# A change to a kernel

A Trainium2 kernel in raw Bass. Each change is traced through the code before it is run; then its result is given, and at the end why.

## The inputs

From the reference program:

~~~python
kernel_name = 'mk_seq_preln_d2_jaxref_r8_9a6016'
~~~

The reference program's inputs, by name, type and shape:

~~~text
L0_attn_x: float32 [16, 256, 128]
L0_attn_Wq: float32 [8, 8]
L0_attn_Wk: float32 [8, 8]
L0_attn_Wv: float32 [8, 8]
L0_attn_Wu: float32 [128, 128]
L0_attn_bu: float32 [128]
L0_ffn_gate_weight: float32 [8, 128]
L0_ffn_w1: float32 [8, 512, 128]
L0_ffn_b1: float32 [8, 512]
L0_ffn_w2: float32 [8, 128, 512]
L0_ffn_b2: float32 [8, 128]
L1_attn_Wq: float32 [128, 128]
L1_attn_Wk: float32 [128, 128]
L1_attn_Wv: float32 [128, 128]
L1_attn_Wproj: float32 [128, 128]
L1_attn_alpha_raw: float32 [16]
L1_attn_beta_raw: float32 [16]
L1_ffn_w_gate: float32 [352, 128]
L1_ffn_w_up: float32 [352, 128]
L1_ffn_w_down: float32 [128, 352]
~~~

## The kernel

This version passes the check below. Parts that the changes do not touch are left out, as marked.

~~~python
from contextlib import ExitStack
import numpy as np
import concourse.bass as bass
from concourse import mybir
F32 = mybir.dt.float32
F32R = mybir.dt.float32r
BF16 = mybir.dt.bfloat16
I32 = mybir.dt.int32
ALU = mybir.AluOpType
ACT = mybir.ActivationFunctionType
AX = mybir.AxisListType
P = 128
B, T, D = 16, 256, 128
TOK = B * T
NT = TOK // P
H = 16
DH = D // H
G = 4
R = H // G
NEG = -1.0e30
EPS = 1.0e-5
E, HID = 8, 512
# ... lines 23 to 26 left out
BLK = 16
LNCH = 4
LNT = NT // LNCH
C_ID, C_HM, C_MS, C_MT, C_ONES, C_SAME, C_COL, C_HMT, C_SEL, C_END = 0, 128, 144, 272, 400, 528, 656, 672, 800, 800 + E * P
QSGN, QKEEP, KSGN, KKEEP, KBIAS, EPSC, ONEC, ZEROC = range(8)
# ... lines 32 to 54 left out
class Tally:
    def __init__(self, engine, sem):
        self.engine, self.sem, self.n, self.loop, self.per = engine, sem, 0, None, 0
    def done(self, instruction):
        instruction.then_inc(self.sem, 1)
        self.n += 1
    def value(self):
        return self.n if self.loop is None else self.loop * self.per + self.n
    def wait(self):
        self.engine.wait_ge(self.sem, self.value())
    def step(self, instruction):
        self.done(instruction)
        self.wait()
    def enter(self, i, per):
        self.loop, self.per, self.start = i, per, self.n
    def leave(self, times):
        assert self.n - self.start == self.per, (self.n - self.start, self.per)
        self.n, self.loop = self.start + times * self.per, None
def build(nc, t, stages=9):
    ctx = ExitStack()
    with ctx:
        def sb(name, shape, dt=F32):
            return ctx.enter_context(nc.sbuf_tensor(name, shape, dt))
        bank = [ctx.enter_context(nc.psum_tensor(f"bank{i}", [P, 512], F32)) for i in range(8)]
        const = sb("const", [P, C_END])
# ... lines 80 to 87 stand in the diff
        def stage(name):
            s = ExitStack()
# ... lines 90 to 97 stand in the diff
                    @block.vector
                    def _(dve):
                        v = Tally(dve, chain)
                        def centre(c):
                            tiles = x[:, c * LNT:(c + 1) * LNT, :]
                            mean = stat[:, 0, c * LNT:(c + 1) * LNT]
                            v.step(dve.tensor_reduce(mean, tiles, AX.X, ALU.add))
                            v.step(dve.tensor_scalar(mean, mean, -1.0 / D, None, ALU.mult))
                            dve.tensor_tensor(xc[:, c % 2], tiles, mean.unsqueeze(2).broadcast_to((P, LNT, D)),
                                              ALU.add).then_inc(centred, 1)
                        def scale(c):
                            dve.wait_ge(squared, c + 1)
                            dve.tensor_reduce(stat[:, 1, c * LNT:(c + 1) * LNT], sq[:, c % 2], AX.X,
                                              ALU.add).then_inc(summed, 1)
                            dve.wait_ge(rooted, c + 1)
                            inv = stat[:, 3, c * LNT:(c + 1) * LNT]
                            v.step(dve.reciprocal(inv, stat[:, 2, c * LNT:(c + 1) * LNT]))
                            scaled = dve.tensor_tensor(sq[:, c % 2], xc[:, c % 2],
                                                       inv.unsqueeze(2).broadcast_to((P, LNT, D)), ALU.mult)
                            if quantize is None:
                                scaled.then_inc(normed, 1)
                            else:
                                v.step(scaled)
                                quantize(dve, v, sq[:, c % 2].rearrange("p k d -> p (k d)"), LNT * D)
                                dve.memset(stat[:, 3, c * LNT:c * LNT + 1], 0.0).then_inc(normed, 1)
# ... lines 123 to 130 left out
                    def _(act):
                        def square(c):
# ... lines 133 to 135 left out
                            act.activation(sq[:, c % 2], xc[:, c % 2], ACT.Square).then_inc(squared, 1)
                        def root(c):
                            act.wait_ge(summed, c + 1)
                            act.activation(stat[:, 2, c * LNT:(c + 1) * LNT], stat[:, 1, c * LNT:(c + 1) * LNT],
                                           ACT.Sqrt, bias=col(EPSC), scale=1.0 / D).then_inc(rooted, 1)
                        def store(c):
                            act.wait_ge(turned, c + 1)
                            for k in range(2):
                                at = (c * LNT + 4 * k) * P
                                act.activation(xnT[:, at:at + 512], bank[(2 * c + k) % 4][:, :],
                                               ACT.Identity).then_inc(stored, 1)
# ... lines 147 to 162 left out
        def loads(engine, sem, pairs):
            for dst, src in pairs:
                engine.dma_start(dst, src).then_inc(sem, 16)
            engine.wait_ge(sem, 16 * len(pairs))
        def end():
            s, _, sem = stage("end")
# ... lines 169 to 172 left out
                    def _(sp):
                        out = t["out"].rearrange("b (u p) d -> p (b u) d", p=P)
                        for c in range(LNCH):
                            sp.dma_start(out[:, c * LNT:(c + 1) * LNT, :],
                                         x[:, c * LNT:(c + 1) * LNT, :]).then_inc(written, 16)
                        sp.wait_ge(written, 16 * LNCH)
        s, sba, sem = stage("att")
        with s:
# ... lines 181 to 192 left out
            with nc.Block() as block:
                @block.sync
                def _(sp):
                    xt = t["L0_attn_x"].rearrange("b (u p) d -> p (b u) d", p=P)
                    pairs = [(const[:, :], t["const"])]
                    pairs += [(wsmall[:, k, :], t[n]) for k, n in
                              enumerate(("L0_attn_Wq", "L0_attn_Wk", "L0_attn_Wv"))]
                    pairs += [(wu[:, :], t["L0_attn_Wu"]), (bu[:, :], t["L0_attn_bu"].rearrange("(a d) -> a d", a=1))]
                    pairs += [(x[:, c * LNT:(c + 1) * LNT, :], xt[:, c * LNT:(c + 1) * LNT, :]) for c in range(LNCH)]
                    loads(sp, s_in, pairs)
                n_in = 16 * (6 + LNCH)
                @block.vector
                def _(dve):
# ... lines 206 to 215 left out
                    for k in range(2):
                        for h in range(H):
                            g, r = h // R, h % R
                            out = wqk[:, k, g, 32 * r:32 * r + 24].rearrange("p (n o) -> p n o", n=3)
                            src = wcol[:, k, :].unsqueeze(1).broadcast_to((P, 3, DH))
# ... lines 221 to 226 left out
                def _(pe):
                    pe.wait_ge(s_in, n_in)
                    pe.wait_ge(s_dve, 1)
                    for k in range(3):
                        pe.matmul(bank[0][:, k * DH:(k + 1) * DH], wrep[:, k, :, :], const[0:DH, C_ID:C_ID + DH],
                                  start=True, stop=True)
                    pe.transpose(bank[1][:, 0:P], wu[:, :], ident).then_inc(s_pe, 1)
# ... lines 234 to 259 left out
            def after(engine, signal, count):
                if not isinstance(count, int) or count > 0:
                    engine.wait_ge(signal, count)
            with nc.Block() as block:
                @block.tensor
                def _(pe):
# ... lines 266 to 273 left out
                    def project_qk(b, g):
                        xs = xnT[:, bass.ts(b, T)]
# ... lines 276 to 278 left out
                    def scores(b, par, g, r):
# ... lines 280 to 282 left out
                        rows = slice(32 * r, 32 * r + 24)
# ... lines 284 to 294 left out
                    def scores_t(b, par, g, r):
# ... lines 296 to 298 left out
                        rows = slice(32 * r, 32 * r + 26)
# ... lines 300 to 337 left out
                    def phase(b, par, _=None):
                        first, final = isinstance(b, int) and b == 0, isinstance(b, int) and b > 0
# ... lines 340 to 404 left out
                def _(act):
# ... lines 406 to 414 left out
                    def split(n, g):
                        act.wait_ge(qk_full, n + 1)
                        after(act, qk_ready, n - 1)
                        act.activation(tmp[:, g % 2, 0, :], bank[1][:, 0:T], ACT.Identity, scale=col(QSGN))
                        act.activation(tmp[:, g % 2, 1, :], bank[1][:, T:2 * T], ACT.Identity, bias=col(KBIAS),
                                       scale=col(KSGN)).then_inc(part, 1)
# ... lines 421 to 453 left out
                def _(dve):
# ... lines 455 to 488 left out
                    def store_y(b):
                        dve.wait_ge(yt_full, b + 1)
                        dve.tensor_copy(ynT[:, :], bank[1][:, 0:T]).then_inc(ynT_ready, 1)
                    def add(b):
# ... lines 493 to 496 left out
                    def phase(b, par, loop=None):
                        first, final = isinstance(b, int) and b == 0, isinstance(b, int) and b > 0
# ... lines 499 to 546 left out
        s, sbf, sem = stage("ffn")
        with s:
# ... lines 549 to 568 left out
                    def _(sp):
                        loads(sp, w_in, [
                            (b1n[:, :], t["L0_ffn_b1"].rearrange("e (c p) -> (e c) p", p=P)),
                            (b2n[:, :], t["L0_ffn_b2"]), (gwn[:, :], t["L0_ffn_gate_weight"]),
                            (w1n[:, :, :], t["L0_ffn_w1"].rearrange("e (c p) d -> p (e c) d", p=P)),
                            (w2n[:, :, :], t["L0_ffn_w2"].rearrange("e d h -> d e h"))])
# ... lines 575 to 594 left out
                    def _(act):
                        for n in range(NCH // 4):
                            act.wait_ge(turned, n + 1)
                            act.activation(w1h[:, 4 * n:4 * n + 4, :], bank[n % 4][:, :], ACT.Identity).then_inc(high, 1)
# ... lines 599 to 619 left out
            with sg:
# ... lines 621 to 625 left out
                count = sbg("count", [P, 1])
# ... lines 627 to 629 left out
                key = sbg("key", [P, 1], I32)
                cand = sbg("cand", [P, 1], I32)
                passed = sbg("passed", [P, 1], I32)
                l_full, xh_ready, counted, summed, g_ready, gt_full, gt_stored, chain = (
# ... lines 634 to 702 left out
            NB = 512
# ... lines 704 to 707 left out
            h_full, h_ready, h_used, g_full, gs_ready, y_used, acc_done, a_full, x_added, chain = (
                sem(n) for n in "h_full h_ready h_used g_full gs_ready y_used acc_done a_full x_added chain".split())
            with nc.Block() as block:
                @block.tensor
                def _(pe):
                    with pe.Fori(0, TOK // NB) as tb:
# ... lines 714 to 721 left out
                        def down(n):
                            e, c = n // CH, n % CH
                            pe.wait_ge(h_ready, tb * NCH + n + 1)
# ... lines 725 to 728 left out
                        def spread(e):
                            pe.matmul(bank[6][:, :], selr[:, e * P:(e + 1) * P], gts, start=True,
                                      stop=True).then_inc(g_full, 1)
# ... lines 732 to 747 left out
                def _(act):
                    with act.Fori(0, TOK // NB) as tb:
                        for n in range(NCH):
                            act.wait_ge(h_full, tb * NCH + n + 1)
                            act.wait_ge(h_used, tb * NCH + max(n - 3, 0))
                            act.activation(hid[:, n % 4, :], bank[n % 4][:, :], ACT.Gelu_apprx_tanh,
                                           bias=b1T[:, n:n + 1]).then_inc(h_ready, 1)
                            if n % CH == 0:
# ... lines 756 to 758 left out
                                act.activation(gs[:, e % 2, :], bank[6][:, :], ACT.Identity).then_inc(gs_ready, 1)
                @block.vector
                def _(dve):
                    v = Tally(dve, chain)
                    with dve.Fori(0, TOK // NB) as tb:
                        v.enter(tb, E - 2)
                        dve.wait_ge(a_full, tb)
                        for e in range(E):
                            dve.wait_ge(h_used, tb * NCH + (e + 1) * CH)
                            dve.wait_ge(gs_ready, tb * E + e + 1)
                            to = acc[:, :] if e == 0 else gated[:, e % 2, :]
                            dve.scalar_tensor_tensor(out=to, in0=bank[4 + e % 2][:, :], scalar=b2T[:, e:e + 1],
                                                     in1=gs[:, e % 2, :], op0=ALU.add, op1=ALU.mult).then_inc(y_used, 1)
                            if e >= 1:
                                dve.wait_ge(y_used, tb * E + e + 1)
                                add = dve.tensor_tensor(acc[:, :], acc[:, :], gated[:, e % 2, :], ALU.add)
                                if e == E - 1:
                                    add.then_inc(acc_done, 1)
                                else:
                                    v.step(add)
                        dve.wait_ge(a_full, tb + 1)
                        xt = x[:, bass.ts(tb, 4), :]
                        dve.tensor_tensor(xt, bank[7][:, :].rearrange("p (u d) -> p u d", u=4), xt,
                                          ALU.add).then_inc(x_added, 1)
                        v.leave(TOK // NB)
        if stages < 3:
            return end()
# ... lines 786 to 801 stand in the diff
                @block.sync
                def _(sp):
                    loads(sp, w_in, [(wn[:, k, :], t["L1_attn_" + n]) for k, n in enumerate(("Wq", "Wk", "Wv", "Wproj"))]
                          + [(raw[:, k:k + 1], t[f"L1_attn_{n}_raw"].rearrange("(h a) -> h a", a=1))
                             for k, n in enumerate(("alpha", "beta"))])
                @block.tensor
                def _(pe):
                    pe.wait_ge(w_in, 16 * 6)
                    for k in range(4):
                        last = pe.transpose(bank[4][:, k * P:(k + 1) * P], wn[:, k, :], ident)
                    last.then_inc(turned, 1)
                    pe.matmul(bank[5][:, 0:2], const[0:H, C_HMT:C_HMT + P], raw[:, :], start=True,
                              stop=True).then_inc(rates_full, 1)
                @block.scalar
                def _(act):
                    act.wait_ge(rates_full, 1)
                    act.activation(rates[:, :], bank[5][:, 0:2], ACT.Sigmoid).then_inc(sig, 1)
# ... lines 819 to 921 stand in the diff
                            pe.wait_ge(ys_read, NBLK)
                        if k >= 2:
                            pe.wait_ge(added, k - 1)
                        for j in range(4):
                            at = (4 * k + j) * P
                            last = pe.matmul(bank[5 + k % 2][:, j * D:(j + 1) * D], yT[:, at:at + P], wT[:, 3, :],
                                             start=True, stop=True)
                        last.then_inc(p_full, 1)
# ... lines 930 to 1036 stand in the diff
                        dve.tensor_tensor(xt, bank[5 + k % 2][:, :].rearrange("p (u d) -> p u d", u=4), xt,
                                          ALU.add).then_inc(added, 1)
        if stages < 4:
            return end()
        s, sbq, sem = stage("fp4")
        with s:
            KC = [(0, P), (P, P), (2 * P, INTER - 2 * P)]
            wgn = sbq("wgn", [P, 2, 3, D])
            wdn = sbq("wdn", [P, INTER])
            wgT = sbq("wgT", [P, 2, INTER])
            wdT = sbq("wdT", [P, 3, D])
            QMAX = 4 * INTER
# ... lines 1049 to 1053 left out
            def quantize(dve, v, data, n):
                nb = n // BLK
                blocks = data.rearrange("p (k c) -> p k c", c=BLK)
                top, inv = qmax[:, 0:nb], qinv[:, 0:nb]
                wide = lambda a: a.unsqueeze(2).broadcast_to((P, nb, BLK))
# ... lines 1059 to 1072 left out
            w_in, w_q, turned, stored, chain = (sem(n) for n in "w_in w_q turned stored chain".split())
            with nc.Block() as block:
                @block.sync
                def _(sp):
                    pairs = []
                    for k, n in enumerate(("gate", "up")):
                        w = t["L1_ffn_w_" + n]
                        pairs += [(wgn[0:m, k, j, :], w[at:at + m, :]) for j, (at, m) in enumerate(KC)]
                    loads(sp, w_in, pairs + [(wdn[:, :], t["L1_ffn_w_down"])])
                @block.vector
                def _(dve):
# ... lines 1084 to 1095 left out
                    dve.tensor_copy(wdT[0:KC[2][1], 2, :], bank[2][0:KC[2][1], 2 * D:3 * D]).then_inc(stored, 1)
# ... lines 1097 to 1107 left out
            NB = 512
            NI = TOK // NB
            xs = sbq("xs", [P, 2, NB])
# ... lines 1111 to 1116 left out
            with nc.Block() as block:
# ... lines 1118 to 1180 left out
                def _(dve):
# ... lines 1182 to 1192 left out
                    def add(i):
# ... lines 1194 to 1205 left out
                def _(sp):
                    out = t["out"].rearrange("b (u p) d -> p (b u) d", p=P)
                    with sp.Fori(0, NI) as i:
                        sp.wait_ge(x_done, i + 1)
                        sp.dma_start(out[:, bass.ts(i, 4), :], x[:, bass.ts(i, 4), :]).then_inc(written, 16)
                    sp.wait_ge(written, 16 * NI)
# ... lines 1212 to 1227 left out
~~~

## The check

Each version is built for the chip and then run in the instruction-level simulator with its race detector on. The run must end, and the outputs must be finite and agree with the reference within bounds. A version can fail by a data race, a semaphore race, a deadlock, NaN or inf, wrong values, a read of memory that it has not written, or a refusal by the build. The simulator fills memory that was never written with NaN and refuses most reads of bytes that still belong to an earlier tile. The race detector takes semaphore waits and drains, with what follows from them, as order. Queue order serves between TensorE's matmuls and transposes, except in the row-tile case below; on another engine it does not order a compute instruction's write after an earlier compute instruction's read, whatever the distance. It also counts as data races, when nothing orders them, two engines on one PSUM bank and 32-partition quadrant, reads included; two matmuls from different row tiles of one tiling mode into one bank and quadrant; and two Pool instructions in which different Q7 cores both read or both write the same 16 partitions, the cores being counted from each operand's start partition. A wait on an engine's compute instruction covers its earlier compute instructions. Most reads of SBUF or PSUM bytes last written under another tensor's name are refused, padding included.

## Change 1, to the kernel above

~~~diff
--- before.py
+++ after.py
@@ -80,8 +80,6 @@
         ident = const[:, C_ID:C_ID + P]
         x = sb("x", [P, NT, D])
         xnT = sb("xnT", [P, TOK])
-        xc = sb("xc", [P, 2, LNT, D])
-        sq = sb("sq", [P, 2, LNT, D])
         stat = sb("stat", [P, 4, NT])
         def col(k):
             return const[:, C_COL + k:C_COL + k + 1]
@@ -90,8 +88,10 @@
             return s, (lambda n, shape, dt=F32: s.enter_context(nc.sbuf_tensor(f"{name}_{n}", shape, dt))), \
                 (lambda n: s.enter_context(nc.semaphore(f"{name}_{n}")))
         def layernorm(name, quantize=None):
-            s, _, sem = stage(name)
+            s, sbl, sem = stage(name)
             with s:
+                xc = sbl("xc", [P, 2, LNT, D])
+                sq = sbl("sq", [P, 2, LNT, D])
                 centred, squared, summed, rooted = sem("centred"), sem("squared"), sem("summed"), sem("rooted")
                 normed, turned, stored, chain = sem("normed"), sem("turned"), sem("stored"), sem("chain")
                 with nc.Block() as block:
@@ -786,16 +786,17 @@
         s, sbt, sem = stage("delta")
         with s:
             TB = 16
+            SUB = 4
+            NS = TB // SUB
             NB = 512
+            NQ = NB // SUB
             wn = sbt("wn", [P, 4, D])
             wT = sbt("wT", [P, 4, D])
-            wrepl = sbt("wrepl", [P, 2, DH, D])
+            sel = sbt("sel", [P, DH, D])
             raw = sbt("raw", [H, 2])
             rates = sbt("rates", [P, 2])
-            inv = sbt("inv", [P, TOK])
+            kn = sbt("kn", [P, TOK])
             bv = sbt("bv", [P, TOK])
-            ksq = sbt("ksq", [P, 2, NB])
-            norm = sbt("norm", [P, 2, NB])
             w_in, turned, stored, rates_full, sig, chain = (
                 sem(n) for n in "w_in turned stored rates_full sig chain".split())
             with nc.Block() as block:
@@ -819,103 +820,206 @@
                 @block.vector
                 def _(dve):
                     v = Tally(dve, chain)
+                    v.done(dve.tensor_copy(
+                        sel[:, :, :].rearrange("p e (h d) -> p e h d", h=H),
+                        ident.rearrange("p (h e) -> p e h", e=DH).unsqueeze(3).broadcast_to((P, DH, H, DH))))
                     dve.wait_ge(turned, 1)
-                    v.step(dve.tensor_copy(wT[:, :, :].rearrange("p a b -> p (a b)"), bank[4][:, :]))
-                    for k in range(2):
-                        src = wT[:, k, :].rearrange("p (h e) -> p e h", e=DH).unsqueeze(3).broadcast_to((P, DH, H, DH))
-                        v.done(dve.tensor_copy(wrepl[:, k, :, :].rearrange("p e (h d) -> p e h d", h=H), src))
+                    v.done(dve.tensor_copy(wT[:, :, :].rearrange("p a b -> p (a b)"), bank[4][:, :]))
                     dve.wait_ge(sig, 1)
                     v.done(dve.tensor_scalar(rates[:, 0:1], rates[:, 0:1], -0.5, None, ALU.mult))
                     v.done(dve.tensor_scalar(rates[:, 1:2], rates[:, 1:2], 0.5, None, ALU.mult))
             layernorm("ln3")
-            k_full, k_sq, n_full, rooted, v_full, v_ready, inv_ready, chain = (
-                sem(n) for n in "k_full k_sq n_full rooted v_full v_ready inv_ready chain2".split())
+            NP = SUB * (SUB - 1) // 2
+            ST = [(0, SUB - 1), (SUB - 1, 2 * SUB - 3), (2 * SUB - 3, NP)]
+            qT = xnT
+            tri = sbt("tri", [P, B, T // SUB, SUB - 1, SUB - 1])
+            hq = sbt("hq", [P, NP, TOK // SUB])
+            sp_, sbp, _ = stage("deltap")
+            with sp_:
+                ksq = sbp("ksq", [P, 2, NB])
+                norm = sbp("norm", [P, 2, NB])
+                inv = sbp("inv", [P, 2, NB])
+                prod = sbp("prod", [P, 2, 2, NP, NQ])
+                gk = sbp("gk", [P, 2, NP, NQ])
+                ct = sbp("ct", [P, 2, 2, NQ])
+                (k_full, k_sq, n_full, rooted, v_full, v_ready, q_full, q_ready, k_ready, pk_ready, pq_ready, pp_full,
+                 g_ready, h_ready, tri_ready, tri_used, zero, chain) = (
+                    sem(n) for n in ("k_full k_sq n_full rooted v_full v_ready q_full q_ready k_ready pk_ready "
+                                     "pq_ready pp_full g_ready h_ready tri_ready tri_used zero chain2").split())
+                NC = TOK // NB
+                def after(engine, signal, count):
+                    if count > 0:
+                        engine.wait_ge(signal, count)
+                def steps_of(a, c):
+                    return a[:, c * NB:(c + 1) * NB].rearrange("p (n t) -> p t n", t=SUB)
+                with nc.Block() as block:
+                    @block.tensor
+                    def _(pe):
+                        def products(c):
+                            pe.wait_ge(pk_ready, c + 1)
+                            pe.wait_ge(pq_ready, c + 1)
+                            after(pe, h_ready, c)
+                            rows = prod[:, c % 2].rearrange("p a k n -> p (a k n)")
+                            for k in range(3):
+                                pe.matmul(bank[5 + k][:, :], const[:, C_SAME:C_SAME + P], rows[:, k * NB:(k + 1) * NB],
+                                          start=True, stop=True).then_inc(pp_full, 1)
+                        for c in range(NC):
+                            xs = xnT[:, c * NB:(c + 1) * NB]
+                            after(pe, k_ready, c - 1)
+                            pe.matmul(bank[c % 2][:, :], wT[:, 1, :], xs, start=True, stop=True).then_inc(k_full, 1)
+                            after(pe, v_ready, c)
+                            pe.matmul(bank[2][:, :], wT[:, 2, :], xs, start=True, stop=True).then_inc(v_full, 1)
+                            after(pe, q_ready, c)
+                            pe.matmul(bank[3][:, :], wT[:, 0, :], xs, start=True, stop=True).then_inc(q_full, 1)
+                            pe.wait_ge(k_sq, c + 1)
+                            after(pe, rooted, c)
+                            pe.matmul(bank[4][:, :], const[:, C_SAME:C_SAME + P], ksq[:, c % 2, :], start=True,
+                                      stop=True).then_inc(n_full, 1)
+                            if c >= 1:
+                                products(c - 1)
+                        products(NC - 1)
+                    @block.scalar
+                    def _(act):
+                        def store_products(c):
+                            after(act, tri_used, c - 1)
+                            g2 = gk[:, c % 2].rearrange("p k n -> p (k n)")
+                            at = slice(c * NQ, (c + 1) * NQ)
+                            act.wait_ge(pp_full, 3 * c + 1)
+                            act.activation(g2[:, 0:NB], bank[5][:, :], ACT.Identity, scale=rates[:, 0:1])
+                            act.wait_ge(pp_full, 3 * c + 2)
+                            act.activation(g2[:, NB:NP * NQ], bank[6][:, 0:2 * NQ], ACT.Identity,
+                                           scale=rates[:, 0:1]).then_inc(g_ready, 1)
+                            act.activation(hq[:, 0:2, at], bank[6][:, 2 * NQ:NB].rearrange("p (k n) -> p k n", k=2),
+                                           ACT.Identity)
+                            act.wait_ge(pp_full, 3 * c + 3)
+                            act.activation(hq[:, 2:NP, at], bank[7][:, :].rearrange("p (k n) -> p k n", k=4),
+                                           ACT.Identity).then_inc(h_ready, 1)
+                        for c in range(NC):
+                            act.wait_ge(k_full, c + 1)
+                            after(act, n_full, c - 1)
+                            act.activation(ksq[:, c % 2, :], bank[c % 2][:, :], ACT.Square).then_inc(k_sq, 1)
+                            act.wait_ge(v_full, c + 1)
+                            act.activation(bv[:, c * NB:(c + 1) * NB], bank[2][:, :], ACT.Identity,
+                                           scale=rates[:, 1:2]).then_inc(v_ready, 1)
+                            act.wait_ge(q_full, c + 1)
+                            act.activation(qT[:, c * NB:(c + 1) * NB], bank[3][:, :], ACT.Identity).then_inc(q_ready, 1)
+                            act.wait_ge(n_full, c + 1)
+                            after(act, k_ready, c - 1)
+                            act.activation(norm[:, c % 2, :], bank[4][:, :], ACT.Sqrt).then_inc(rooted, 1)
+                            if c >= 1:
+                                store_products(c - 1)
+                        store_products(NC - 1)
+                    @block.vector
+                    def _(dve):
+                        v = Tally(dve, chain)
+                        def lower(c):
+                            g, cc = gk[:, c % 2], ct[:, c % 2]
+                            dve.wait_ge(g_ready, c + 1)
+                            v.step(dve.tensor_tensor(cc, g[:, 3:5, :], g[:, 0:1, :].broadcast_to((P, 2, NQ)), ALU.mult))
+                            v.step(dve.tensor_tensor(g[:, 1:3, :], g[:, 1:3, :], cc, ALU.add))
+                            v.step(dve.tensor_tensor(cc, g[:, 1:4:2, :], g[:, 5:6, :].broadcast_to((P, 2, NQ)), ALU.mult))
+                            dve.tensor_tensor(g[:, 2:5:2, :], g[:, 2:5:2, :], cc, ALU.add).then_inc(tri_ready, 1)
+                        for c in range(NC):
+                            dve.wait_ge(rooted, c + 1)
+                            v.step(dve.tensor_scalar(norm[:, c % 2, :], norm[:, c % 2, :], 1e-12, None, ALU.max))
+                            v.step(dve.reciprocal(inv[:, c % 2, :], norm[:, c % 2, :]))
+                            dve.tensor_tensor(kn[:, c * NB:(c + 1) * NB], bank[c % 2][:, :], inv[:, c % 2, :],
+                                              ALU.mult).then_inc(k_ready, 1)
+                            dve.wait_ge(k_ready, c + 1)
+                            after(dve, h_ready, c - 1)
+                            k4 = steps_of(kn, c)
+                            for st, (lo, hi) in enumerate(ST):
+                                last = dve.tensor_tensor(prod[:, c % 2, 0, lo:hi, :], k4[:, st + 1:SUB, :],
+                                                         k4[:, st:st + 1, :].broadcast_to((P, hi - lo, NQ)), ALU.mult)
+                            last.then_inc(pk_ready, 1)
+                            if c >= 1:
+                                lower(c - 1)
+                        lower(NC - 1)
+                    @block.gpsimd
+                    def _(pool):
+                        pool.memset(tri[:, :, :, :, :], 0.0).then_inc(zero, 1)
+                        pool.wait_ge(zero, 1)
+                        def spread(c):
+                            pool.wait_ge(tri_ready, c + 1)
+                            nb = NB // T
+                            for st, (lo, hi) in enumerate(ST):
+                                last = pool.tensor_copy(
+                                    tri[:, nb * c:nb * (c + 1), :, st:, st].rearrange("p b n t -> p t (b n)"),
+                                    gk[:, c % 2, lo:hi, :])
+                            last.then_inc(tri_used, 1)
+                        for c in range(NC):
+                            pool.wait_ge(k_ready, c + 1)
+                            pool.wait_ge(q_ready, c + 1)
+                            after(pool, h_ready, c - 1)
+                            k4, q4 = steps_of(kn, c), steps_of(qT, c)
+                            for st, (lo, hi) in enumerate(ST):
+                                last = pool.tensor_tensor(prod[:, c % 2, 1, lo:hi, :], q4[:, st + 1:SUB, :],
+                                                          k4[:, st:st + 1, :].broadcast_to((P, hi - lo, NQ)), ALU.mult)
+                            last.then_inc(pq_ready, 1)
+                            if c >= 1:
+                                spread(c - 1)
+                        spread(NC - 1)
+            NBT = B * TB
+            NBLK = T // TB
+            HB = B // 2
+            kview = kn[:, :].rearrange("p (b t) -> p b t", b=B)
+            qview = qT[:, :].rearrange("p (b t) -> p b t", b=B)
+            bview = bv[:, :].rearrange("p (b t) -> p b t", b=B)
+            hview = hq[:, :, :].rearrange("p k (b n) -> p k b n", b=B)
+            yT = kn
+            yview = yT[:, :].rearrange("p (b t) -> p b t", b=B)
+            kb = sbt("kb", [P, 2, B, TB, DH])
+            qb = sbt("qb", [P, 2, B, TB, DH])
+            ub = sbt("ub", [P, 2, B, TB])
+            trib = sbt("trib", [P, 2, B, NS, SUB - 1, SUB - 1])
+            state = sbt("state", [P, 2, NS, B, DH])
+            mk = sbt("mk", [P, 2, HB, SUB, DH])
+            dot = sbt("dot", [P, 2, HB, SUB])
+            tw = sbt("tw", [P, 2, HB, SUB - 1, SUB - 1])
+            tws = sbt("tws", [P, 2, HB, SUB - 1])
+            outer = sbt("outer", [P, 2, HB, DH, SUB])
+            delta = sbt("delta", [P, 2, HB, DH])
+            mq = sbt("mq", [P, TB, B, DH])
+            corr = sbt("corr", [P, SUB - 1, NS, SUB, B])
+            (r_full, k_in, q_in, b_in, blk_done, mq_ready, ys_full, ys_read, zero, chain, p_full, added) = (
+                sem(n) for n in "r_full k_in q_in b_in blk_done mq_ready ys_full ys_read zero3 chain3 p_full added".split())
+            def blocks(engine, phase):
+                with engine.Fori(0, (NBLK - 2) // 2) as i:
+                    for k in range(2):
+                        phase(i * 2 + (k + 1), i * (2 * TB) + (k + 1) * TB, (k + 1) % 2)
             with nc.Block() as block:
                 @block.tensor
                 def _(pe):
-                    for c in range(TOK // NB):
-                        xs = xnT[:, c * NB:(c + 1) * NB]
-                        if c >= 2:
-                            pe.wait_ge(k_sq, c - 1)
-                        pe.matmul(bank[c % 2][:, :], wT[:, 1, :], xs, start=True, stop=True).then_inc(k_full, 1)
-                        if c >= 2:
-                            pe.wait_ge(v_ready, c - 1)
-                        pe.matmul(bank[2 + c % 2][:, :], wT[:, 2, :], xs, start=True, stop=True).then_inc(v_full, 1)
-                        pe.wait_ge(k_sq, c + 1)
-                        if c >= 2:
-                            pe.wait_ge(rooted, c - 1)
-                        pe.matmul(bank[4 + c % 2][:, :], const[:, C_SAME:C_SAME + P], ksq[:, c % 2, :], start=True,
-                                  stop=True).then_inc(n_full, 1)
-                @block.scalar
-                def _(act):
-                    for c in range(TOK // NB):
-                        act.wait_ge(k_full, c + 1)
-                        if c >= 2:
-                            act.wait_ge(n_full, c - 1)
-                        act.activation(ksq[:, c % 2, :], bank[c % 2][:, :], ACT.Square).then_inc(k_sq, 1)
-                        act.wait_ge(v_full, c + 1)
-                        act.activation(bv[:, c * NB:(c + 1) * NB], bank[2 + c % 2][:, :], ACT.Identity,
-                                       scale=rates[:, 1:2]).then_inc(v_ready, 1)
-                        act.wait_ge(n_full, c + 1)
-                        if c >= 2:
-                            act.wait_ge(inv_ready, c - 1)
-                        act.activation(norm[:, c % 2, :], bank[4 + c % 2][:, :], ACT.Sqrt).then_inc(rooted, 1)
-                @block.vector
-                def _(dve):
-                    v = Tally(dve, chain)
-                    for c in range(TOK // NB):
-                        dve.wait_ge(rooted, c + 1)
-                        v.step(dve.tensor_scalar(norm[:, c % 2, :], norm[:, c % 2, :], 1e-12, None, ALU.max))
-                        dve.reciprocal(inv[:, c * NB:(c + 1) * NB], norm[:, c % 2, :]).then_inc(inv_ready, 1)
-            NBT = B * TB
-            NBLK = T // TB
-            HB = B // 2
-            xview = xnT[:, :].rearrange("p (b t) -> p b t", b=B)
-            iview = inv[:, :].rearrange("p (b t) -> p b t", b=B)
-            bview = bv[:, :].rearrange("p (b t) -> p b t", b=B)
-            yT = sbt("yT", [P, TOK])
-            yview = yT[:, :].rearrange("p (b t) -> p b t", b=B)
-            kraw = sbt("kraw", [P, NBT, DH])
-            kb = sbt("kb", [P, 2, B, TB, DH])
-            qb = sbt("qb", [P, 2, B, TB, DH])
-            bvb = sbt("bvb", [P, 2, B, TB])
-            state = sbt("state", [P, 2, TB, B, DH])
-            mk = sbt("mk", [P, 2, HB, DH])
-            dot = sbt("dot", [P, 2, HB])
-            upd = sbt("upd", [P, 2, HB])
-            outer = sbt("outer", [P, 2, HB, DH])
-            mq = sbt("mq", [P, TB, B, DH])
-            spare = sbt("spare", [P, 1])
-            (r_full, k_in, q_in, b_in, kb_ready, blk_done, mq_ready, ys_full, ys_read, chain, p_full, added) = (
-                sem(n) for n in "r_full k_in q_in b_in kb_ready blk_done mq_ready ys_full ys_read chain3 p_full added".split())
-            with nc.Block() as block:
-                @block.tensor
-                def _(pe):
-                    def project(n, t0):
-                        xs = xview[:, :, bass.ds(t0, TB)]
+                    def spread(n, t0):
                         for m in range(8):
-                            if m < 4:
-                                pe.wait_ge(q_in, n * 4)
-                            else:
-                                pe.wait_ge(k_in, n * 4 + m - 3)
+                            if m >= 4:
+                                pe.wait_ge(k_in, n * 4 + (m - 3))
+                            elif not isinstance(n, int) or n > 0:
+                                pe.wait_ge(q_in, n * 4 + (m - 3))
+                            rows = (kview if m < 4 else qview)[:, :, bass.ds(t0, TB)]
                             for j in range(2):
-                                last = pe.matmul(bank[m % 4][:, j * NBT:(j + 1) * NBT],
-                                                 wrepl[:, 1 - m // 4, 2 * (m % 4) + j, :], xs, start=True, stop=True)
+                                last = pe.matmul(bank[m % 4][:, j * NBT:(j + 1) * NBT], sel[:, 2 * (m % 4) + j, :],
+                                                 rows, start=True, stop=True)
                             last.then_inc(r_full, 1)
                     def sum_y(n):
-                        pe.wait_ge(mq_ready, n + 2)
-                        pe.wait_ge(ys_read, n)
+                        pe.wait_ge(mq_ready, n + 1)
+                        if not isinstance(n, int) or n > 0:
+                            pe.wait_ge(ys_read, n)
                         rows = mq[:, :, :, :].rearrange("p t b e -> p e (t b)")
                         for e in range(DH):
-                            last = pe.matmul(bank[4][:, 0:NBT], ident, rows[:, e, :], start=(e == 0), stop=(e == DH - 1))
+                            pe.matmul(bank[4][:, 0:NBT], ident, rows[:, e, :], start=(e == 0), stop=False)
+                        for st in range(SUB - 1):
+                            last = pe.matmul(bank[4][:, 0:NBT], ident,
+                                             corr[:, st, :, :, :].rearrange("p n t b -> p (n t b)"),
+                                             start=False, stop=(st == SUB - 2))
                         last.then_inc(ys_full, 1)
-                    project(0, 0)
-                    with pe.Fori(0, NBLK // 2 - 1) as i:
+                    spread(0, 0)
+                    spread(1, TB)
+                    sum_y(0)
+                    with pe.Fori(0, (NBLK - 2) // 2) as i:
                         for k in range(2):
-                            project(i * 2 + (k + 1), i * (2 * TB) + (k + 1) * TB)
-                            sum_y(i * 2 + k)
-                    project(NBLK - 1, (NBLK - 1) * TB)
-                    sum_y(NBLK - 2)
+                            spread(i * 2 + (k + 2), i * (2 * TB) + (k + 2) * TB)
+                            sum_y(i * 2 + (k + 1))
                     sum_y(NBLK - 1)
                     for k in range(NT // 4):
                         if k == 0:
@@ -930,107 +1034,120 @@
                 @block.scalar
                 def _(act):
                     def evacuate(n, t0, par):
+                        if not isinstance(n, int) or n > 1:
+                            act.wait_ge(blk_done, n - 1)
+                            act.wait_ge(mq_ready, n - 1)
+                        act.activation(ub[:, par, :, :], bview[:, :, bass.ds(t0, TB)], ACT.Identity)
+                        act.activation(trib[:, par, :, :, :, :].rearrange("p b n t s -> p b (n t s)"),
+                                       tri[:, :, :, :, :].rearrange("p b n t s -> p b (n t s)")[
+                                           :, :, bass.ds(n * (NS * (SUB - 1) ** 2), NS * (SUB - 1) ** 2)],
+                                       ACT.Identity).then_inc(b_in, 1)
                         for m in range(8):
-                            act.wait_ge(r_full, n * 8 + m + 1)
-                            if m == 0:
-                                act.wait_ge(kb_ready, n)
-                            if m == 4:
-                                act.wait_ge(mq_ready, n)
-                            to = kraw[:, :, :] if m < 4 else qb[:, par].rearrange("p b t e -> p (b t) e")
+                            act.wait_ge(r_full, n * 8 + (m + 1))
+                            to = (kb if m < 4 else qb)[:, par].rearrange("p b t e -> p (b t) e")
                             e = 2 * (m % 4)
                             act.activation(to[:, :, e:e + 2].rearrange("p n e -> p e n"),
                                            bank[m % 4][:, :].rearrange("p (e n) -> p e n", e=2),
                                            ACT.Identity).then_inc(k_in if m < 4 else q_in, 1)
-                        act.wait_ge(blk_done, n)
-                        act.activation(bvb[:, par, :, :], bview[:, :, bass.ds(t0, TB)], ACT.Identity).then_inc(b_in, 1)
                     def store_y(n, t0):
                         act.wait_ge(ys_full, n + 1)
                         act.activation(yview[:, :, bass.ds(t0, TB)],
                                        bank[4][:, 0:NBT].rearrange("p (t b) -> p b t", t=TB),
                                        ACT.Identity).then_inc(ys_read, 1)
                     evacuate(0, 0, 0)
-                    with act.Fori(0, NBLK // 2 - 1) as i:
+                    evacuate(1, TB, 1)
+                    store_y(0, 0)
+                    with act.Fori(0, (NBLK - 2) // 2) as i:
                         for k in range(2):
-                            evacuate(i * 2 + (k + 1), i * (2 * TB) + (k + 1) * TB, (k + 1) % 2)
-                            store_y(i * 2 + k, i * (2 * TB) + k * TB)
-                    evacuate(NBLK - 1, (NBLK - 1) * TB, 1)
-                    store_y(NBLK - 2, (NBLK - 2) * TB)
+                            evacuate(i * 2 + (k + 2), i * (2 * TB) + (k + 2) * TB, k)
+                            store_y(i * 2 + (k + 1), i * (2 * TB) + (k + 1) * TB)
                     store_y(NBLK - 1, (NBLK - 1) * TB)
                 @block.gpsimd
                 def _(pool):
-                    def norm_keys(n, t0, par):
-                        pool.wait_ge(k_in, n * 4 + 4)
-                        pool.wait_ge(blk_done, n)
-                        pool.tensor_tensor(kb[:, par], kraw[:, :, :].rearrange("p (b t) e -> p b t e", b=B),
-                                           iview[:, :, bass.ds(t0, TB)].unsqueeze(3).broadcast_to((P, B, TB, DH)),
-                                           ALU.mult).then_inc(kb_ready, 1)
-                    def times_query(n, par):
-                        pool.wait_ge(blk_done, n + 2)
+                    def times_query(n, t0, par):
                         pool.wait_ge(q_in, n * 4 + 4)
-                        pool.wait_ge(ys_full, n)
-                        pool.tensor_tensor(mq[:, :, :, :], state[:, par], qb[:, par].rearrange("p b t e -> p t b e"),
-                                           ALU.mult).then_inc(mq_ready, 1)
-                    norm_keys(0, 0, 0)
-                    with pool.Fori(0, NBLK // 2 - 1) as i:
-                        for k in range(2):
-                            norm_keys(i * 2 + (k + 1), i * (2 * TB) + (k + 1) * TB, (k + 1) % 2)
-                            times_query(i * 2 + k, k)
-                    norm_keys(NBLK - 1, (NBLK - 1) * TB, 1)
-                    times_query(NBLK - 2, 0)
-                    times_query(NBLK - 1, 1)
+                        if not isinstance(n, int) or n > 0:
+                            pool.wait_ge(ys_full, n)
+                        pool.wait_ge(blk_done, n + 1)
+                        for k in range(NS):
+                            pool.tensor_tensor(
+                                mq[:, k * SUB:(k + 1) * SUB, :, :],
+                                state[:, par, k].unsqueeze(1).broadcast_to((P, SUB, B, DH)),
+                                qb[:, par, :, k * SUB:(k + 1) * SUB, :].rearrange("p b t e -> p t b e"), ALU.mult)
+                        u4 = ub[:, par, :, :].rearrange("p b (n t) -> p n t b", t=SUB)
+                        for st, (lo, hi) in enumerate(ST):
+                            last = pool.tensor_tensor(
+                                corr[:, st, :, st + 1:SUB, :],
+                                hview[:, lo:hi, :, bass.ds(n * NS, NS)].rearrange("p k b n -> p n k b"),
+                                u4[:, :, st:st + 1, :].broadcast_to((P, NS, hi - lo, B)), ALU.mult)
+                        last.then_inc(mq_ready, 1)
+                    pool.memset(corr[:, :, :, :, :], 0.0).then_inc(zero, 1)
+                    pool.wait_ge(zero, 1)
+                    times_query(0, 0, 0)
+                    blocks(pool, times_query)
+                    times_query(NBLK - 1, 0, 1)
                 @block.vector
                 def _(dve):
                     v = Tally(dve, chain)
                     v.step(dve.memset(state[:, 0, 0, :, :], 0.0))
-                    dve.engine_nop().then_inc(blk_done, 1)
-                    dve.engine_nop().then_inc(mq_ready, 1)
-                    def steps(n, par, last=False):
-                        dve.wait_ge(kb_ready, n + 1)
+                    def steps(n, _, par):
+                        first, last = isinstance(n, int) and n == 0, isinstance(n, int) and n > 0
+                        dve.wait_ge(k_in, n * 4 + 4)
                         dve.wait_ge(b_in, n + 1)
-                        dve.wait_ge(blk_done, n + 1)
-                        dve.wait_ge(mq_ready, n)
-                        ready = [None, None]
-                        for tt in range(TB):
-                            for op in range(5):
+                        ready = [v.value(), None]
+                        for k in range(NS):
+                            ops = 9 if not (last and k == NS - 1) else 6
+                            for op in range(ops):
                                 for half in range(2):
                                     bs = slice(half * HB, (half + 1) * HB)
-                                    key = kb[:, par, bs, tt, :]
-                                    now = state[:, par, tt, bs, :]
-                                    if op == 4 and tt == TB - 1:
-                                        if last:
-                                            continue
-                                        nxt = state[:, 1 - par, 0, bs, :]
-                                        if half == 0:
-                                            dve.wait_ge(mq_ready, n + 1)
-                                    elif op == 4:
-                                        nxt = state[:, par, tt + 1, bs, :]
+                                    steps = slice(k * SUB, (k + 1) * SUB)
+                                    key = kb[:, par, bs, steps, :]
+                                    now = state[:, par, k, bs, :]
+                                    u = ub[:, par, bs, steps]
+                                    nxt = state[:, par, k + 1, bs, :] if k + 1 < NS else state[:, 1 - par, 0, bs, :]
                                     if ready[half] is not None:
                                         dve.wait_ge(chain, ready[half])
+                                    elif half == 1 and not first:
+                                        dve.wait_ge(blk_done, n)
                                     if op == 0:
-                                        ins = dve.tensor_tensor(mk[:, half], now, key, ALU.mult)
+                                        ins = dve.tensor_tensor(
+                                            mk[:, half], now.unsqueeze(2).broadcast_to((P, HB, SUB, DH)), key, ALU.mult)
                                     elif op == 1:
                                         ins = dve.tensor_reduce(dot[:, half], mk[:, half], AX.X, ALU.add)
                                     elif op == 2:
-                                        ins = dve.scalar_tensor_tensor(
-                                            out=upd[:, half], in0=dot[:, half], scalar=rates[:, 0:1],
-                                            in1=bvb[:, par, bs, tt], op0=ALU.mult, op1=ALU.add)
+                                        ins = dve.scalar_tensor_tensor(out=u, in0=dot[:, half], scalar=rates[:, 0:1],
+                                                                       in1=u, op0=ALU.mult, op1=ALU.add)
                                     elif op == 3:
-                                        ins = dve.tensor_tensor(outer[:, half], key,
-                                                                upd[:, half].unsqueeze(2).broadcast_to((P, HB, DH)),
-                                                                ALU.mult)
+                                        ins = dve.tensor_tensor(
+                                            tw[:, half], trib[:, par, bs, k, :, :],
+                                            u[:, :, 0:SUB - 1].unsqueeze(2).broadcast_to((P, HB, SUB - 1, SUB - 1)),
+                                            ALU.mult)
+                                    elif op == 4:
+                                        ins = dve.tensor_reduce(tws[:, half], tw[:, half], AX.X, ALU.add)
+                                    elif op == 5:
+                                        ins = dve.tensor_tensor(u[:, :, 1:SUB], u[:, :, 1:SUB], tws[:, half], ALU.add)
+                                    elif op == 6:
+                                        ins = dve.tensor_tensor(
+                                            outer[:, half], key.rearrange("p b t e -> p b e t"),
+                                            u.unsqueeze(2).broadcast_to((P, HB, DH, SUB)), ALU.mult)
+                                    elif op == 7:
+                                        ins = dve.tensor_reduce(delta[:, half], outer[:, half], AX.X, ALU.add)
                                     else:
-                                        ins = dve.tensor_tensor(nxt, now, outer[:, half], ALU.add)
-                                    v.done(ins)
-                                    ready[half] = v.value()
-                        dve.wait_ge(chain, v.value())
-                        dve.memset(spare[:, :], 0.0).then_inc(blk_done, 1)
-                    with dve.Fori(0, NBLK // 2 - 1) as i:
-                        v.enter(i, 2 * TB * 5 * 2)
+                                        if k == NS - 1 and half == 0 and not first:
+                                            dve.wait_ge(mq_ready, n)
+                                        ins = dve.tensor_tensor(nxt, now, delta[:, half], ALU.add)
+                                    if k == NS - 1 and op == ops - 1 and half == 1:
+                                        ins.then_inc(blk_done, 1)
+                                    else:
+                                        v.done(ins)
+                                        ready[half] = v.value()
+                    steps(0, 0, 0)
+                    with dve.Fori(0, (NBLK - 2) // 2) as i:
+                        v.enter(i, 2 * (NS * 9 * 2 - 1))
                         for k in range(2):
-                            steps(i * 2 + k, k)
-                        v.leave(NBLK // 2 - 1)
-                    steps(NBLK - 2, 0)
-                    steps(NBLK - 1, 1, last=True)
+                            steps(i * 2 + (k + 1), 0, (k + 1) % 2)
+                        v.leave((NBLK - 2) // 2)
+                    steps(NBLK - 1, 0, 1)
                     for k in range(NT // 4):
                         dve.wait_ge(p_full, k + 1)
                         xt = x[:, 4 * k:4 * k + 4, :]
~~~

### Trace

1. The hunks, in order.
 - `xc` and `sq` leave the global buffers and become `sbl` tensors of each `layernorm` stage.
 - Delta setup: `wrepl`, the whole-sequence `inv`, `ksq` and `norm` go; `sel`, `kn` and `SUB=4, NS=4, NQ=128` come. The DVE fills `sel` from `ident`.
 - New block "deltap": `tri`, `hq`, `prod`, `gk`, `ct`, banks 0-7 and 18 semaphores; `qT = xnT`.
 - Recurrence: `steps` handles four tokens at a time; `ub`, `trib`, `corr` are new; `yT = kn`; PE, ACT, Pool and DVE loops are peeled differently.

2. Space. Global: 7296 + 16384 + 16384 + 512 = 40576. Delta persistent: 2048 + 2048 + 4096 + 16 + 16384 + 16384 + 36864 (`tri`) + 24576 (`hq`) = 102416. Recurrence: 32768 (`kb`, `qb`) + 2048 + 4608 + 4096 + 2048 + 256 + 576 + 192 + 2048 + 512 + 8192 + 3072 = 60416. The sum is 203408 bytes against about 212992 usable, as the Trainium skill's SBUF page gives it (224 KiB less 16). The margin is over 9 KB. "deltap" adds only 32768 and is closed before the recurrence tensors are made.

3. Do freed bytes get read under a new name? `xc` is written by `centre` and `sq` by `square` before use. `tri` is wholly memset; `hq` is written as `0:2` and `2:NP` for all eight `at` slices; `mq` by four sub-blocks; `corr` by memset; `state[:, 0, 0]` by memset and the other slots by op 8 before they are read. Every new tensor has a writer first. Any use of `xc` or `sq` in left-out lines is not visible.

4. Triangular algebra. `ST` = (0,3), (3,5), (5,6), so pairs are A10, A20, A30, A21, A31, A32. `lower` makes g1 = A20 + A21·A10 and g2 = A30 + A31·A10, then adds g1·A32 to g2 and A21·A32 to g4. That is the inverse of the unit triangle, with A already scaled by `rates[:, 0:1]`. `tri[..., st:, st]` receives 3-st rows, matching `hi - lo`; b and n merge since 64·9 = 576.

5. Query term. The old code multiplied the state before step tt by q at tt, so only s < t contributes inside a group. `prod[:, c % 2, 1]` holds q at `st+1:` times k at `st`, and `corr[:, st, :, st + 1:SUB, :]` takes it times the solved `ub`; other cells stay zero. Columns (n t b) match `mq`'s (t b). Values agree.

6. "deltap" banks. Three matmuls cover 1536 columns: bank 5 has key pairs 0-3, bank 6 pairs 4-5 then query pairs 0-1, bank 7 query pairs 2-5; ACT copies precisely those ranges. Could PE overwrite bank c%2 while DVE reads it for `kn`? At c=2 `after(pe, k_ready, c - 1)` waits for 1, chunk 0's read. ACT's Square precedes DVE's read through `rooted`. Banks 2, 3 and 4 wait for `v_ready`, `q_ready`, `rooted` at c; banks 5-7 for `h_ready` at c. No shared access remains.

7. Is overwriting `xnT` with q early? ACT waits `q_full` c+1, the third matmul on chunk c, and matmuls finish in program order per the TensorE page; all readers of that chunk are done.

8. Two-slot buffers. `prod` slot at c=2: DVE and Pool wait `h_ready` 1, after `pp_full` 3. `gk` at c=2: ACT waits `tri_used` 1. `norm` waits `k_ready` c-1; `ksq` waits `n_full` c-1; `inv` and `ct` are covered by DVE's own later waits on `k_ready` and `chain`. `ct` inside `lower` is separated by `v.step`. DVE and Pool write different halves of `prod`; Pool uses all partitions from zero, so its cores keep to their own.

9. Can this block cycle? At c=1, PE issues `products(0)` after the norm matmul, needing `pk_ready` 1 and `pq_ready` 1 from iteration 0. ACT's `store_products(0)` follows, then `lower(0)`, then `spread(0)`. At c=7 the same holds, and the tails `products(7)`, `store_products(7)`, `lower(7)`, `spread(7)` follow one another. No cycle.

10. Recurrence banks. For m<4, PE waits `q_in` at 4n+m-3: n=1, m=0 gives 1, the q evacuation of bank 0 in block 0. For m≥4 it waits `k_in` at 4n+m-3. `r_full` 8n+m+1 agrees on ACT. Block 15 follows the same counts.

11. Reuse by parity. `evacuate(2)` waits `blk_done` 1 and `mq_ready` 1, so DVE has finished with `kb`, `ub`, `trib` and Pool with `qb`, `ub` of block 0. Op 8 of the last group in block n waits `mq_ready` n before writing `state[:, 1 - par, 0]`, which Pool read in block n-1; slots 1-3 rewritten in block n were read in block n-2, covered by the wait in block n-1. `mq` and `corr` wait `ys_full` n.

12. DVE chain. A block has 4·9·2 = 72 operations, one of which increments `blk_done`, so 71, and `v.enter(i, 142)` matches two blocks. Half 0 starts on `v.value()`, which includes its op 8; half 1 starts on `blk_done` n. In block 0 half 1 has no wait, but the memset was stepped. Each op then waits its own half's predecessor, and halves use disjoint bytes. The last block ends at op 5 and increments `blk_done` there, giving 16.

13. Is `yT = kn` safe? `store_y(n)` writes block n's columns after `ys_full` n+1; PE's `spread(n)` came before that `sum_y(n)`, and `spread(n+1)` reads other columns. Bank 4 waits `ys_read` n.

14. Deadlock: PE runs `spread(n+1)` then `sum_y(n)`, ACT `evacuate(n+1)` then `store_y(n)`. Of DVE and Pool, `evacuate(2)` needs only block 0 finished, which precedes `sum_y(0)`. The loop runs seven trips, covering spreads 2-15 and sums 1-14, then sum 15.

15. Operands: `mk`, `tw`, `outer`, `mq` and `corr` use three free dims, which fits the three 3-D patterns of the tensor_tensor layout in the Trainium skill's DVE operand page. Pool touches no PSUM; each new matmul has 256 or 512 columns in one bank. The new `after` takes integers only; its printed later calls pass integers, and left-out lines of fp4 cannot be judged.

16. Weighing: no fault was found. The riskiest access is ACT's write of y into `kn`, closed by `act.wait_ge(ys_full, n + 1)`; next is Pool's late read of `state`, closed by `dve.wait_ge(mq_ready, n)`. The forecast is a pass, with residual doubt over left-out lines.

Verdict before the run: it passes the check (chance of passing: 84 in 100).

### Result

The version passed the check.

## Why change 1 passed

A near version failed with a data race:

~~~text
RaceCondition: Single-core race (core 0)
READ(delta_state) without proper synchronization with prior op WRITE(delta_state) which is DVE instruction #1422, but this READ is only synchronized with DVE instructions through #1421.
Prior Instruction I-4945 : DVE TensorTensor wait:S[delta_chain3]>=70 out=[dt.float32@delta_state_set+512:[[1024, 128], [1, 64]]] in=[dt.float32@delta_state_set+384:[[1024, 128], [1, 64]], dt.float32@delta_delta_set:[[128, 128], [1, 64]]] op=AluOpType.add  update:S[delta_chain3]++1
[cut]
~~~

From that version to this one:

~~~diff
--- before.py
+++ after.py
@@ -1095,5 +1095,5 @@
                         dve.wait_ge(k_in, n * 4 + 4)
                         dve.wait_ge(b_in, n + 1)
-                        ready = [None, None]
+                        ready = [v.value(), None]
                         for k in range(NS):
                             ops = 9 if not (last and k == NS - 1) else 6
~~~

The easiest place to break was the hand-over of `state` between blocks. Op 8 of group 3 writes slot 0 of the other parity, and op 0 of the next block reads it as `now`, both on the vector engine. `ready = [v.value(), None]` orders half 0; `dve.wait_ge(blk_done, n)` orders half 1.

The near version had `ready = [None, None]`, so half 0's op 0 waited on nothing from the engine's own previous block. The message fits: the write at +512 (parity 1, slot 0) takes its input at +384 (parity 0, slot 3), 64 elements, so it is half 0's op 8 in block 0. Its wait of 70 is op 7 of that half: 1 for the memset plus 34 × 2 + 1. Its own count is 72, which is `v.value()` as block 1 begins. The last wait on `chain` before it, of half 1's op 8, covers only op 7, matching "through #1421". The reader is cut off; likely it is op 0, half 0 of block 1.

The deciding rule, from the check and the message, is that vector queue order is not order. The Trainium skill's VectorE page likewise says the drain does not make a same-engine read-after-write safe, though one intervening op removed the stale read there. Half 1's op 8 intervenes here, so what the near version would do on a chip is not shown.

The trace in hindsight. The forecast was right. Step 12 decided it: "Half 0 starts on `v.value()`, which includes its op 8" is exactly the line that the near version lacked. Recounted: 40576 + 102416 + 60416 = 203408 bytes; 72 operations less one gives 71, twice 142; `blk_done` ends at 16; the loop makes seven trips. Steps 3 and 15 left open the left-out lines that might use `xc`, `sq` or a changed `after`, and the pass settles those for the simulator. Step 16 ranked the `kn` overwrite and Pool's read of `state` as riskiest; both are closed, but the near run shows that the vector engine's own hand-over of `state` was the narrow place.

To carry over. When a loop of interleaved chains is cut into blocks and its end-of-block wait is removed, check that each chain's first operation in a block waits for that chain's last write in the previous block, even on the same vector engine.
